# A change to a kernel

A Trainium2 kernel in raw Bass. Each change is traced through the code before it is run; then its result is given, and at the end why.

## The inputs

From the reference program:

~~~python
kernel_name = 'mk_seq_postln_d1_jaxref_r4_32d902'
_drawn_inputs = setup_inputs
def setup_inputs(seed: int=0):
    np.random.seed(seed)
    _w = jnp.asarray
    def _L0_attn_setup():
        import jax, jax.numpy as jnp
        import numpy as np
        B, N, D_IN, D_OUT, HEADS = (4, 1024, 256, 256, 16)
        D_HEAD = D_OUT // HEADS
        key = jax.random.key(seed)
        ks = jax.random.split(key, 5)
        x = jax.random.normal(ks[0], (B, N, D_IN), dtype=jnp.float32)
        s_in = 1.0 / np.sqrt(D_IN)
        s_out = 1.0 / np.sqrt(D_OUT)
        Wq = jax.random.normal(ks[1], (D_IN, D_OUT), dtype=jnp.float32) * s_in
        Wk = jax.random.normal(ks[2], (D_IN, D_OUT), dtype=jnp.float32) * s_in
        Wv = jax.random.normal(ks[3], (D_IN, D_OUT), dtype=jnp.float32) * s_in
        Wo = jax.random.normal(ks[4], (D_OUT, D_OUT), dtype=jnp.float32) * s_out
        bo = jnp.zeros((D_OUT,), dtype=jnp.float32)
        return {'x': x, 'Wq': Wq, 'Wk': Wk, 'Wv': Wv, 'Wo': Wo, 'bo': bo}
    _L0_attn_in = _L0_attn_setup()
    def _L0_ffn_setup():
        import jax, jax.numpy as jnp
        import numpy as np
        TOP_K = 2
        CAP_FACTOR = 1.25
        def _gelu(x):
            return 0.5 * x * (1.0 + jnp.tanh(jnp.sqrt(2.0 / jnp.pi) * (x + 0.044715 * x ** 3)))
        key = jax.random.key(seed)
        ks = jax.random.split(key, 6)
        B, S, D, F, E = (4, 512, 256, 1024, 8)
        return {'hidden_states': jax.random.normal(ks[0], (B, S, D), dtype=jnp.float32), 'wr': jax.random.normal(ks[1], (E, D), dtype=jnp.float32) * 0.02, 'w1': jax.random.normal(ks[2], (E, D, F), dtype=jnp.float32) * 0.02, 'b1': jnp.zeros((E, F), dtype=jnp.float32), 'w2': jax.random.normal(ks[3], (E, F, D), dtype=jnp.float32) * 0.02, 'b2': jnp.zeros((E, D), dtype=jnp.float32)}
    _L0_ffn_in = _L0_ffn_setup()
    _d = {'L0_attn_x': _L0_attn_in['x'], 'L0_attn_Wq': _L0_attn_in['Wq'], 'L0_attn_Wk': _L0_attn_in['Wk'], 'L0_attn_Wv': _L0_attn_in['Wv'], 'L0_attn_Wo': _L0_attn_in['Wo'], 'L0_attn_bo': _L0_attn_in['bo'], 'L0_ffn_wr': _L0_ffn_in['wr'], 'L0_ffn_w1': _L0_ffn_in['w1'], 'L0_ffn_b1': _L0_ffn_in['b1'], 'L0_ffn_w2': _L0_ffn_in['w2'], 'L0_ffn_b2': _L0_ffn_in['b2']}
    _x0 = _d['L0_attn_x']
    _d['L0_attn_x'] = jax.random.normal(jax.random.fold_in(jax.random.key(seed), 1), (16, 1024, 256), dtype=_x0.dtype)
    del _x0
    return _d
def setup_inputs(seed=0):
    import zlib
    import numpy as np
    out = dict(_drawn_inputs(seed))
    spreads = {'L0_attn_bo': (0.0, 0.1), 'L0_ffn_b1': (0.0, 0.306), 'L0_ffn_b2': (0.0, 0.1)}
    factors = {'L0_attn_Wq': 8.0, 'L0_attn_Wk': 8.0, 'L0_attn_Wv': 8.0, 'L0_attn_Wo': 8.0}
    for name, (base, spread) in spreads.items():
        noise = np.random.default_rng([zlib.crc32(name.encode()), seed]).standard_normal(out[name].shape)
        drawn = base * np.exp(spread * noise) if base else spread * noise
        out[name] = jnp.asarray(drawn.astype(out[name].dtype))
    for name, factor in factors.items():
        out[name] = (out[name] * factor).astype(out[name].dtype)
    return out
~~~

## The kernel

This version passes the check below. Parts that the changes do not touch are left out, as marked.

~~~python
import numpy as np
import concourse.bass as bass
from concourse import mybir
from contextlib import ExitStack
def build(nc, x, x_t, wq, wk, wv_t, wo, wo_t, bo, bo_t, wr_t, w1, b1_t, w2, b2, out):
    F = mybir.dt.float32
    R = mybir.dt.float32r
    I = mybir.dt.int32
    ALU = mybir.AluOpType
    ACT = mybir.ActivationFunctionType
    X = mybir.AxisListType.X
    NB, N, D = x.shape
    E, _, FF = w1.shape
    P = 128
    T = NB * N
    TILES = N // P
    PAIRS = TILES // 2
    DK = D // P
    FT = FF // P
    CAP = max(8, int(T * 2 // E * 1.25))
    SLOTS = E * CAP
    TCOLS = SLOTS // P
    BLK = 256
    UNITS = 4
    BT = BLK // P
# ... lines 26 to 28 left out
    EPS = 1e-5
    DROPPED = float(2 ** 23)
    assert FT == 2 * UNITS and CAP % BLK == 0 and NB % 2 == 0 and E % 2 == 0 and TILES == 8 and DK == 2 and FT == 8
# ... lines 32 to 41 stand in the diff
    with outer:
        def sem(name):
            return outer.enter_context(nc.semaphore(name))
        def sems(name, n):
            return [sem(f"{name}{i}") for i in range(n)]
        apart = sem("apart")
        def wait_apart(eng, which, value):
            eng.wait_ge(which, value)
            eng.sem_inc(apart, 1)
        def keep(name, shape, dt=F):
            return outer.enter_context(nc.sbuf_tensor(name, shape, dt))
# ... lines 53 to 67 left out
        with ExitStack() as phase:
            def sb(name, shape, dt=F):
                return phase.enter_context(nc.sbuf_tensor(name, shape, dt))
            def ps(name, shape):
                return phase.enter_context(nc.psum_tensor(name, shape, F))
            DX = D + E
# ... lines 74 to 94 left out
            zk, zq = sb("zk", [P, 2, DK]), sb("zq", [P, 2, TILES])
            rzk, rzq = sb("rzk", [P, DK]), sb("rzq", [P, TILES])
# ... lines 97 to 102 stand in the diff
            second = sb("second", [P, TILES, E])
            eq = sb("eq", [P, TILES, E])
            score = sb("score", [P, TILES, E])
            pick = sb("pick", [P, 2, TILES, E])
# ... lines 107 to 113 left out
            late = sb("late", [P, TILES, E])
            slot_f, slot_i = sb("slot_f", [P, 2, TILES]), sb("slot_i", [P, 2, TILES], I)
            slot_p, slot_c = sb("slot_p", [P, 2, TILES], I), sb("slot_c", [P, 2, TILES], I)
            gap, gap_exp = sb("gap", [P, TILES]), sb("gap_exp", [P, TILES])
            gate_sum = sb("gate_sum", [P, TILES])
# ... lines 119 to 128 stand in the diff
            early_in = x1_sb[1][:, :, :].rearrange("p t d -> p (t d)")
            wv_in = late_in[:, 0:DK * D].rearrange("p (k d) -> p k d", k=DK)
# ... lines 131 to 148 left out
            pads_made, pads_stored = sem("pads_made"), sem("pads_stored")
# ... lines 150 to 156 left out
            g_hi_done, g_lo_done = sem("g_hi_done"), sem("g_lo_done")
            m_ready, m_raw_done, m_hi_done, m_lo_done = sem("m_ready"), sem("m_raw_done"), sem("m_hi_done"), sem("m_lo_done")
            o_ready, r_done, stats_done, mean_done = sem("o_ready"), sem("r_done"), sem("stats_done"), sem("mean_done")
            norm_step, norm_ready = sem("norm_step"), sem("norm_ready")
            x1_done, x1_stored = sem("x1_done"), sems("x1_stored", 2)
            mask_ready, rank_ready = sem("mask_ready"), sem("rank_ready")
# ... lines 163 to 168 stand in the diff
            def batches(eng, body, peeled=1):
                for pair in range(peeled):
                    for u in range(2):
                        body(pair, u, pair == 0 and u == 0, False)
                with eng.Fori(peeled, NB // 2 - 1) as pair:
                    for u in range(2):
                        body(pair, u, False, False)
                for u in range(2):
                    body(NB // 2 - 1, u, False, u == 1)
            block_a = phase.enter_context(nc.Block())
            @block_a.sync
            def _(sp):
# ... lines 181 to 199 left out
                sp.wait_ge(xt_lo_done, 2)
# ... lines 201 to 234 stand in the diff
                count = [0]
                def made(ins):
                    count[0] += 1
                    ins.then_inc(const_step, 1)
                    pool.wait_ge(const_step, count[0])
# ... lines 240 to 252 left out
                made(nc.gpsimd.tensor_copy(slot_base[:, :], ints[:, 1, :]))
                made(nc.gpsimd.tensor_copy(slot_next[:, :], slot_base[:, :]))
                made(nc.gpsimd.tensor_scalar(slot_end[:, :], slot_base[:, :], float(CAP), None, ALU.add))
# ... lines 256 to 262 stand in the diff
                    wait_apart(pool, mean_done, b + 1)
                    nc.gpsimd.tensor_scalar(rstd[:, :], mean_var[:, :, 1], EPS, None, ALU.add).then_inc(norm_step, 1)
                    pool.wait_ge(norm_step, 3 * b + 1)
                    nc.gpsimd.tensor_tensor(rstd[:, :], rstd[:, :], minus_half[:, :], ALU.pow).then_inc(norm_step, 1)
                    pool.wait_ge(norm_step, 3 * b + 2)
# ... lines 268 to 273 stand in the diff
                        for c in range(2):
                            pool.indirect_dma_start(
# ... lines 276 to 289 stand in the diff
            @block_a.scalar
            def _(act):
                def split_xt_hi(b, u, first=False):
# ... lines 293 to 300 left out
                def q_softmax(b, u, j, x_free=None):
# ... lines 302 to 307 left out
                    nc.scalar.activation(x_raw[u][:, 2 * j:2 * j + 2, D:DX], q_ps[:, :, D:DX], ACT.Copy).then_inc(lx_done, 1)
                def normalize(b, u, half):
                    if half == 0:
                        act.wait_ge(norm_ready, b + 1)
                    for t in range(half * TILES // 2, (half + 1) * TILES // 2):
                        ins = nc.scalar.activation(x1_sb[u][:, t, 0:D], x1_sb[u][:, t, 0:D], ACT.Identity,
# ... lines 314 to 319 stand in the diff
                split_xt_hi(0, 0, True)
# ... lines 321 to 332 left out
                def body(pair, u, first, last):
# ... lines 334 to 360 left out
                        split_xt_hi(b + 2, u)
# ... lines 362 to 367 stand in the diff
                    if not first:
                        act.wait_ge(m_ready, b)
                    nc.scalar.activation(g_hi[:, :, :], g_sum, ACT.Copy).then_inc(g_hi_done, 1)
# ... lines 371 to 385 left out
                    if not first:
# ... lines 387 to 396 stand in the diff
                V = nc.vector
# ... lines 398 to 438 left out
                for i in range(DK):
# ... lines 440 to 446 stand in the diff
                        ins.then_inc(route_step, 1)
                        state["k"] += 1
                        dve.wait_ge(route_step, ROUTE_STEPS * b + state["k"])
# ... lines 450 to 474 left out
                    def address(pair, scattered):
                        both = slot[:, :, :].rearrange("p (a t) e -> p a t e", a=1).broadcast_to([P, 2, TILES, E])
                        step(V.tensor_tensor(pick[:, :, :, :], pick[:, :, :, :], both, ALU.mult))
                        step(V.tensor_reduce(slot_f[:, :, :], pick[:, :, :, :], X, ALU.add))
                        step(V.tensor_copy(slot_i[:, :, :], slot_f[:, :, :]))
# ... lines 480 to 491 stand in the diff
                        V.tensor_tensor(gate[:, 1, :], gap_exp[:, :], gate[:, 0, :], ALU.mult).then_inc(slots_ready, 1)
                        assert state["k"] == ROUTE_STEPS, state["k"]
                    return choose, scale_gap, ranked, place, address, gates
                def split_weights_lo(half):
                    part = slice(half * W1, (half + 1) * W1)
                    dve.wait_ge(w_hi_done, half + 1)
                    V.tensor_tensor(w_lo[0][:, part], w_raw[:, part], w_hi[0][:, part].bitcast(F), ALU.subtract).then_inc(w_split, 1)
                def statistics(b, u):
                    for t in range(TILES):
                        V.bn_stats(stats[:, t, :], x1_sb[u][:, t, 0:D]).then_inc(stats_done, 1)
                    wait_apart(dve, stats_done, TILES * (b + 1))
                    for t in range(TILES):
                        ins = V.bn_aggr(mean_var[:, t, :], stats[:, t, :])
                    ins.then_inc(mean_done, 1)
                def body(pair, u, first, last):
# ... lines 507 to 550 left out
                    def qt(j):
                        dve.wait_ge(qt_hi_done, PAIRS * b + j + 1)
                        V.tensor_tensor(qt_lo[:, j % 2, :], t_ps[:, j % 2, :], qt_hi[:, j % 2, :].bitcast(F),
                                        ALU.subtract).then_inc(qt_lo_done, 1)
                    def residual(j):
# ... lines 556 to 562 stand in the diff
                                                   ALU.mult, ALU.add).then_inc(r_done, 1)
# ... lines 564 to 770 left out
        with ExitStack() as phase:
            def sb(name, shape, dt=F):
                return phase.enter_context(nc.sbuf_tensor(name, shape, dt))
            def ps(name, shape):
# ... lines 775 to 785 stand in the diff
            h_lo = sb("h_lo", [P, UNITS, 2 * BLK], R)
# ... lines 787 to 798 stand in the diff
            y_raw_done, y_done, b2_loaded = sem("y_raw_done"), sem("y_done"), sem("b2_loaded")
            block_b = phase.enter_context(nc.Block())
            def blocks_of(eng, e):
                return (eng.value_load(plan[0:1, bass.ds(e, 1)], min_val=4, max_val=BLOCKS),
# ... lines 803 to 815 stand in the diff
                sp.dma_start(table_in[:, :, :].rearrange("p c w -> p (c w)"), table_rows).then_inc(table_loaded, 16)
                sp.dma_start(b2_sb[:, :], b2.rearrange("(a e) d -> a (e d)", a=1).broadcast_to([P, E * D])).then_inc(b2_loaded, 16)
                with sp.Fori(0, E - 1) as e:
                    sp.wait_ge(w_split, 2 + 8 * 2 * e)
                    load_expert(sp, e + 1)
            @block_b.gpsimd
            def _(pool):
# ... lines 823 to 880 stand in the diff
                        for i in range(2):
                            half = h_ps[:, g, i * BLK:(i + 1) * BLK]
                            nc.scalar.activation(half, half, ACT.Gelu_apprx_tanh,
                                                 bias=b1_sb[:, bass.ds(e * FT + 2 * g + i, 1)]).then_inc(gelu_done, 1)
# ... lines 885 to 918 stand in the diff
                            dve.wait_ge(w_split, 3 + e * 16 + piece * 2)
                            V.tensor_tensor(w_lo[1 - eu][:, part], w_raw[:, part], w_hi[1 - eu][:, part].bitcast(F),
                                            ALU.subtract).then_inc(w_split, 1)
                    wait_apart(dve, h_used, (n + 1) * UNITS)
                    V.tensor_tensor(y_raw[:, :, :], y_ps[:, :, :],
                                    b2_sb[:, bass.ds(e * D, D)].rearrange("p (a d) -> p a d", a=1).broadcast_to([P, BT, D]),
                                    ALU.add).then_inc(y_raw_done, 1)
# ... lines 926 to 941 stand in the diff
                    pe.wait_ge(gathered, 16 * BT * (n + 1))
# ... lines 943 to 950 left out
                def body(n, e, eu):
# ... lines 952 to 985 left out
                    down(1)
# ... lines 987 to 1066 stand in the diff
    from concourse.bass_utils import run_bass_kernel_spmd
    x = np.ascontiguousarray(L0_attn_x)
    NB, N, D = x.shape
    P, TILES = 128, N // 128
    E, FF = L0_ffn_b1.shape
# ... lines 1072 to 1088 left out
~~~

## The check

Each version is built for the chip and then run in the instruction-level simulator with its race detector on. The run must end, and the outputs must be finite and agree with the reference within bounds. A version can fail by a data race, a semaphore race, a deadlock, NaN or inf, wrong values, a read of memory that it has not written, or a refusal by the build. The simulator fills memory that was never written with NaN and refuses most reads of bytes that still belong to an earlier tile. The race detector takes semaphore waits and drains, with what follows from them, as order. Queue order serves between TensorE's matmuls and transposes, except in the row-tile case below; on another engine it does not order a compute instruction's write after an earlier compute instruction's read, whatever the distance. It also counts as data races, when nothing orders them, two engines on one PSUM bank and 32-partition quadrant, reads included; two matmuls from different row tiles of one tiling mode into one bank and quadrant; and two Pool instructions in which different Q7 cores both read or both write the same 16 partitions, the cores being counted from each operand's start partition. A wait on an engine's compute instruction covers its earlier compute instructions. Most reads of SBUF or PSUM bytes last written under another tensor's name are refused, padding included.

## Change 1, to the kernel above

~~~diff
--- before.py
+++ after.py
@@ -32,10 +32,10 @@
     x_rows = x.rearrange("b (p t) d -> b p (t d)", t=TILES)
     xt_rows = x_t.rearrange("b (k p) n -> b p k n", p=P)
     x1_dram = nc.dram_tensor("x1_rows", (T + BLK, D), F, kind="Internal").ap()
-    acc_dram = nc.dram_tensor("sum_rows", (T + BLK, D), F, kind="Internal").ap()
-    table_dram = nc.dram_tensor("slot_table", (SLOTS, 2), I, kind="Internal").ap()
+    EW = 4
+    table_dram = nc.dram_tensor("slot_table", (SLOTS, EW), I, kind="Internal").ap()
     x1_store = x1_dram[0:T, :].rearrange("(b p t) d -> b p (t d)", p=P, t=TILES)
-    acc_store = acc_dram[0:T, :].rearrange("(b p t) d -> b p (t d)", p=P, t=TILES)
+    out_dram = out.rearrange("b n d -> (b n) d")
     out_store = out.rearrange("b (p t) d -> b p (t d)", t=TILES)
     table_rows = table_dram.rearrange("(p c) w -> p (c w)", p=P)
     outer = ExitStack()
@@ -97,6 +97,8 @@
             stats = sb("stats", [P, TILES, 6])
             mean_var = sb("mean_var", [P, TILES, 2])
             rstd, nshift = sb("rstd", [P, TILES]), sb("nshift", [P, TILES])
+            again = [sb(f"again{i}", [P, TILES]) for i in range(2)]
+            alone = sb("alone", [P, TILES, D])
             minus_half = sb("minus_half", [P, TILES])
             tri_f, ones_f = sb("tri_f", [P, P]), sb("ones_f", [P, P])
             ident_r, tri_r, ones_r = sb("ident_r", [P, P], R), sb("tri_r", [P, P], R), sb("ones_r", [P, P], R)
@@ -119,10 +121,11 @@
             order_w = sb("order_w", [P, E])
             ints = sb("ints", [P, 2, E], I)
             where = [sb(f"where{i}", [P, 2, TILES], I) for i in range(2)]
-            entry = [sb(f"entry{i}", [P, 2, TILES, 2], I) for i in range(2)]
+            entry = [sb(f"entry{i}", [P, 2, TILES, EW], I) for i in range(2)]
+            leads = sb("leads", [P, 2, TILES], I)
             blocks_f = sb("blocks_f", [P, 2 * E + 1])
             counts = sb("counts", [P, E])
-            pad_entries = sb("pad_entries", [P, TCOLS, 2], I)
+            pad_entries = sb("pad_entries", [P, TCOLS, EW], I)
             zero_rows = sb("zero_rows", [P, D])
             warm = sb("warm", [P, 1])
             late_in = x1_sb[0][:, :, :].rearrange("p t d -> p (t d)")
@@ -163,6 +166,8 @@
             gap_ready, gap_exp_done = sem("gap_ready"), sem("gap_exp_done")
             route_step, slots_ready = sem("route_step"), sem("slots_ready")
             entries_written = sems("entries_written", 2)
+            again_step = sem("again_step")
+            again_done, alone_done, alone_stored = sem("again_done"), sem("alone_done"), sem("alone_stored")
             const_step = sem("const_step")
             w_hi_done = sem("w_hi_done")
             plan_step = sem("plan_step")
@@ -201,34 +206,41 @@
                 load_xt(2)
                 sp.wait_ge(pads_made, 2)
                 sp.dma_start(table_rows, pad_entries[:, :, :].rearrange("p c w -> p (c w)")).then_inc(pads_stored, 16)
-                for rows_dram in (x1_dram, acc_dram):
-                    for t in range(BT):
-                        sp.dma_start(rows_dram[T + t * P:T + (t + 1) * P, :], zero_rows[:, :]).then_inc(pads_stored, 16)
+                for t in range(BT):
+                    sp.dma_start(x1_dram[T + t * P:T + (t + 1) * P, :], zero_rows[:, :]).then_inc(pads_stored, 16)
                 load_expert(sp, 0)
                 sp.dma_start(b1_sb[:, :], b1_t).then_inc(bias_loaded, 16)
                 sp.wait_ge(xt_lo_done, 3)
                 load_xt(3)
+                def store_alone(b):
+                    sp.wait_ge(alone_done, b + 1)
+                    sp.dma_start(out_store[b], alone[:, :, :].rearrange("p t d -> p (t d)")).then_inc(alone_stored, 16)
                 def body(pair, u, x_left=True, xt_left=True):
                     b = pair * 2 + u
                     if x_left:
                         sp.wait_ge(r_done, (b + 1) * TILES)
                         load_x(b + 2, u)
+                    if not (isinstance(pair, int) and pair == 0 and u == 0):
+                        store_alone(b - 1)
                     if xt_left:
                         sp.wait_ge(xt_lo_done, b + 4)
                         load_xt(b + 4)
                     sp.wait_ge(x1_done, b + 1)
-                    for rows in (x1_store, acc_store):
-                        sp.dma_start(rows[b].rearrange("p (t d) -> p t d", d=D), x1_sb[u][:, :, 0:D]).then_inc(x1_stored[u], 16)
-                with sp.Fori(0, NB // 2 - 2) as pair:
+                    sp.dma_start(x1_store[b].rearrange("p (t d) -> p t d", d=D), x1_sb[u][:, :, 0:D]).then_inc(x1_stored[u], 16)
+                for u in range(2):
+                    body(0, u)
+                with sp.Fori(1, NB // 2 - 2) as pair:
                     for u in range(2):
                         body(pair, u)
                 for u in range(2):
                     body(NB // 2 - 2, u, xt_left=False)
                 for u in range(2):
                     body(NB // 2 - 1, u, x_left=False, xt_left=False)
+                store_alone(NB - 1)
                 for u in range(2):
-                    sp.wait_ge(x1_stored[u], 32 * (NB // 2))
-                sp.wait_ge(pads_stored, 16 * (1 + 2 * BT))
+                    sp.wait_ge(x1_stored[u], 16 * (NB // 2))
+                sp.wait_ge(alone_stored, 16 * NB)
+                sp.wait_ge(pads_stored, 16 * (1 + BT))
                 sp.wait_ge(bias_loaded, 16)
             @block_a.gpsimd
             def _(pool):
@@ -256,7 +268,9 @@
                 nc.gpsimd.memset(minus_half[:, :], -0.5).then_inc(consts_made, 1)
                 nc.gpsimd.memset(zero_rows[:, :], 0.0).then_inc(pads_made, 1)
                 made(nc.gpsimd.memset(pad_entries[:, :, :], 0))
-                nc.gpsimd.iota(pad_entries[:, :, 0].rearrange("p (a t) -> p a t", t=BT), pattern=[[0, TCOLS // BT], [P, BT]], base=T, channel_multiplier=1).then_inc(pads_made, 1)
+                for w in range(2):
+                    made(nc.gpsimd.iota(pad_entries[:, :, w].rearrange("p (a t) -> p a t", t=BT), pattern=[[0, TCOLS // BT], [P, BT]], base=T, channel_multiplier=1))
+                nc.gpsimd.memset(leads[:, :, :], 0).then_inc(pads_made, 1)
                 def norm_chain(b):
                     if not (isinstance(b, int) and b == 0):
                         pool.wait_ge(x1_done, b)
@@ -268,6 +282,16 @@
                     nc.gpsimd.tensor_tensor(nshift[:, :], mean_var[:, :, 0], rstd[:, :], ALU.mult).then_inc(norm_step, 1)
                     wait_apart(pool, norm_step, 3 * b + 3)
                     nc.gpsimd.tensor_scalar(nshift[:, :], nshift[:, :], -1.0, None, ALU.mult).then_inc(norm_ready, 1)
+                def norm_again(b, u):
+                    if not (isinstance(b, int) and b < 2):
+                        pool.wait_ge(alone_done, b - 1)
+                    nc.gpsimd.tensor_tensor(again[u][:, :], mean_var[:, :, 1], rstd[:, :], ALU.mult).then_inc(again_step, 1)
+                    pool.wait_ge(again_step, 3 * b + 1)
+                    nc.gpsimd.tensor_tensor(again[u][:, :], again[u][:, :], rstd[:, :], ALU.mult).then_inc(again_step, 1)
+                    wait_apart(pool, again_step, 3 * b + 2)
+                    nc.gpsimd.tensor_scalar(again[u][:, :], again[u][:, :], EPS, None, ALU.add).then_inc(again_step, 1)
+                    pool.wait_ge(again_step, 3 * b + 3)
+                    nc.gpsimd.tensor_tensor(again[u][:, :], again[u][:, :], minus_half[:, :], ALU.pow).then_inc(again_done, 1)
                 def scatter(b, u):
                     wait_apart(pool, slots_ready, b + 1)
                     for t in range(TILES):
@@ -276,14 +300,16 @@
                                 out=table_dram, out_offset=bass.IndirectOffsetOnAxis(ap=where[u][:, c, t:t + 1], axis=0),
                                 in_=entry[u][:, c, t, :], in_offset=None,
                                 bounds_check=SLOTS - 1, oob_is_err=False).then_inc(entries_written[u], 16)
-                pool.wait_ge(pads_stored, 16 * (1 + 2 * BT))
+                pool.wait_ge(pads_stored, 16 * (1 + BT))
                 def body(pair, u, first, last):
                     b = pair * 2 + u
                     if not first:
                         norm_chain(b - 1)
+                        norm_again(b - 1, 1 - u)
                         scatter(b - 1, 1 - u)
-                batches(pool, body)
+                batches(pool, body, peeled=2)
                 norm_chain(NB - 1)
+                norm_again(NB - 1, 1)
                 scatter(NB - 1, 1)
                 for u in range(2):
                     pool.wait_ge(entries_written[u], 16 * 2 * TILES * (NB // 2))
@@ -314,6 +340,13 @@
                                                    bias=nshift[:, t:t + 1], scale=rstd[:, t:t + 1])
                     if half:
                         ins.then_inc(x1_done, 1)
+                def renormalize(b, u):
+                    act.wait_ge(again_done, b + 1)
+                    if not (isinstance(b, int) and b == 0):
+                        act.wait_ge(alone_stored, 16 * b)
+                    for t in range(TILES):
+                        ins = nc.scalar.activation(alone[:, t, :], x1_sb[u][:, t, 0:D], ACT.Copy, scale=again[u][:, t:t + 1])
+                    ins.then_inc(alone_done, 1)
                 def gate_exp(b):
                     act.wait_ge(gap_ready, b + 1)
                     nc.scalar.activation(gap_exp[:, :], gap[:, :], ACT.Exp).then_inc(gap_exp_done, 1)
@@ -362,6 +395,8 @@
                     kt_out(3)
                     if more:
                         q_softmax(b + 1, 1 - u, 1)
+                    if not first and not (isinstance(b, int) and b == 1):
+                        renormalize(b - 2, u)
                     if not first:
                         gate_exp(b - 1)
                     act.wait_ge(kt_used, PAIRS * (b + 1))
@@ -387,10 +422,13 @@
                         normalize(b - 1, 1 - u, 1)
                     if more:
                         k_softmax(b + 1, 1 - u, 1)
-                batches(act, body)
+                batches(act, body, peeled=2)
                 gate_exp(NB - 1)
                 for half in range(2):
                     normalize(NB - 1, 1, half)
+                renormalize(NB - 2, 0)
+                act.wait_ge(x1_done, NB)
+                renormalize(NB - 1, 1)
                 nc.scalar.activation(warm[:, :], rstd[:, 0:1], ACT.Gelu_apprx_tanh)
             @block_a.vector
             def _(dve):
@@ -440,7 +478,7 @@
                     V.tensor_tensor(wvo_lo[:, i, :], m_ps[i], wvo_hi[:, i, :].bitcast(F), ALU.subtract).then_inc(wvo_split, 1)
                 over_tiles = lambda a: a.rearrange("p (a e) -> p a e", a=1).broadcast_to([P, TILES, E])
                 over_experts = lambda a: a.rearrange("p (t a) -> p t a", a=1).broadcast_to([P, TILES, E])
-                ROUTE_STEPS = 23
+                ROUTE_STEPS = 25
                 def router(b, u, state):
                     logit = x1_sb[u][:, :, D:DX]
                     def step(ins):
@@ -480,12 +518,21 @@
                         V.tensor_scalar(slot_p[:, :, :], slot_i[:, :, :], P - 1, None, ALU.bitwise_and)
                         step(V.tensor_scalar(slot_c[:, :, :], slot_i[:, :, :], P.bit_length() - 1, None,
                                              ALU.arith_shift_right))
+                        V.tensor_tensor(leads[:, 0, :], slot_i[:, 1, :], slot_i[:, 0, :], ALU.is_ge)
+                        step(V.tensor_tensor(leads[:, 1, :], slot_i[:, 0, :], slot_i[:, 1, :], ALU.is_ge))
                         if scattered:
                             dve.wait_ge(entries_written[u], 16 * 2 * TILES * pair)
-                            V.tensor_scalar(entry[u][:, :, :, 0], entry[u][:, :, :, 0], 2 * N, None, ALU.add)
+                            step(V.tensor_scalar(entry[u][:, :, :, 0], entry[u][:, :, :, 0], 2 * N, None, ALU.add))
+                        else:
+                            state["k"] += 1
+                            V.tensor_copy(late[:, 0, :], slot_f[:, 0, :]).then_inc(route_step, 1)
+                        V.scalar_tensor_tensor(entry[u][:, :, :, 1], leads[:, :, :], DROPPED, entry[u][:, :, :, 0], ALU.mult, ALU.add)
+                        for c in range(2):
+                            V.scalar_tensor_tensor(entry[u][:, c, :, 3].bitcast(F), slot_f[:, 1 - c, :], DROPPED, leads[:, c, :],
+                                                   ALU.is_ge, ALU.is_ge)
                         V.scalar_tensor_tensor(where[u][:, :, :], slot_p[:, :, :], float(TCOLS), slot_c[:, :, :], ALU.mult, ALU.add)
                     def gates():
-                        gate = entry[u][:, :, :, 1].bitcast(F)
+                        gate = entry[u][:, :, :, 2].bitcast(F)
                         dve.wait_ge(gap_exp_done, b + 1)
                         step(V.tensor_scalar(gate_sum[:, :], gap_exp[:, :], 1.0, None, ALU.add))
                         step(V.reciprocal(gate[:, 0, :], gate_sum[:, :]))
@@ -556,7 +603,8 @@
                         if j == 0:
                             dve.wait_ge(lx_done, PAIRS * (b + 1))
                             if not (isinstance(pair, int) and pair == 0):
-                                dve.wait_ge(x1_stored[u], 32 * pair)
+                                dve.wait_ge(x1_stored[u], 16 * pair)
+                                dve.wait_ge(alone_done, b - 1)
                         for t in (2 * j, 2 * j + 1):
                             dve.wait_ge(o_ready, TILES * b + t + 1)
                             V.scalar_tensor_tensor(x1_sb[u][:, t, :], y_at[t % 2], rzq[:, t:t + 1], x_raw[u][:, t, :],
@@ -775,11 +823,14 @@
                 return phase.enter_context(nc.psum_tensor(name, shape, F))
             w_hi[1] = sb("w_hi1", [P, 2 * DK * FF], R)
             w_lo[1] = sb("w_lo1", [P, 2 * DK * FF], R)
-            table_in = sb("table_in", [P, TCOLS, 2], I)
-            table = sb("table", [P, BT + TCOLS + BT, 2], I)
-            pick_idx = sb("pick_idx", [P, BT], I)
-            put_idx = sb("put_idx", [P, BT], I)
-            put_gate = sb("put_gate", [P, BT])
+            table_in = sb("table_in", [P, TCOLS, EW], I)
+            table = sb("table", [P, BT + TCOLS + BT, EW], I)
+            pick_idx, base_idx, put_idx = (sb(f"{n}_idx", [P, BT], I) for n in ("pick", "base", "put"))
+            put_gate, put_last, put_part = (sb(f"put_{n}", [P, BT]) for n in ("gate", "last", "part"))
+            stats = sb("stats_b", [P, BT, 6])
+            mean_var = sb("mean_var_b", [P, BT, 2])
+            rstd, mean, minus_half = sb("rstd_b", [P, BT]), sb("mean_b", [P, BT]), sb("minus_half_b", [P, BT])
+            sb("spare", [P, 16])
             rows = sb("rows", [P, BT, D])
             xt_hi, xt_lo = sb("bt_hi", [P, DK, BLK], R), sb("bt_lo", [P, DK, BLK], R)
             h_hi = sb("h_hi", [P, UNITS, 2 * BLK], R)
@@ -787,12 +838,17 @@
             b2_sb = sb("b2_sb", [P, E * D])
             y_raw = sb("y_raw", [P, BT, D])
             y = sb("y", [P, BT, D])
+            x1_next = sb("x1_next", [P, BT, D])
+            base = sb("base", [P, BT, D])
             h_ps = ps("h_ps", [P, UNITS, 2 * BLK])
             y_ps = ps("y_ps", [P, BT, D])
             t_ps = ps("tb_ps", [P, 2 * BLK])
             table_loaded, table_padded = sem("table_loaded"), sem("table_padded")
             idx_ready, gathered = sem("idx_ready"), sem("gathered")
-            put_ready, added = sem("put_ready"), sem("added")
+            put_ready, put_done = sem("put_ready"), sem("put_done")
+            next_done, base_done, base_loaded = sem("next_done"), sem("base_done"), sem("base_loaded")
+            var_done, root_done = sem("var_done"), sem("root_done")
+            sum_step, base_ready, last_ready, put_idx_ready = sem("sum_step"), sem("base_ready"), sem("last_ready"), sem("put_idx_ready")
             xt_ready, bt_hi_done, bt_lo_done = sem("xt_ready"), sem("bt_hi_done"), sem("bt_lo_done")
             h_ready, gelu_done, h_hi_done, h_lo_done, h_used = (
                 sem("h_ready"), sem("gelu_done"), sem("h_hi_done"), sem("h_lo_done"), sem("h_used"))
@@ -803,13 +859,15 @@
                         eng.value_load(plan[0:1, bass.ds(e + E, 1)], min_val=0, max_val=(E - 1) * BLOCKS))
             def all_blocks(eng):
                 return eng.value_load(plan[0:1, 2 * E:2 * E + 1], min_val=4 * E, max_val=E * BLOCKS)
-            def experts(eng, body, between=None):
+            def experts(eng, body, between=None, first_body=None):
                 with eng.Fori(0, E // 2) as half:
                     for eu in range(2):
                         if between is not None:
                             between(half, eu)
                         blocks, before = blocks_of(eng, half * 2 + eu)
-                        with eng.Fori(0, blocks) as block:
+                        if first_body is not None:
+                            first_body(before, half * 2 + eu, eu)
+                        with eng.Fori(0 if first_body is None else 1, blocks) as block:
                             body(before + block, half * 2 + eu, eu)
             @block_b.sync
             def _(sp):
@@ -823,58 +881,99 @@
                 G = nc.gpsimd
                 G.memset(table[:, 0:BT, :], 0).then_inc(table_padded, 1)
                 G.memset(table[:, BT + TCOLS:, :], 0).then_inc(table_padded, 1)
-                pool.wait_ge(table_padded, 2)
-                G.iota(table[:, 0:BT, 0], pattern=[[P, BT]], base=T, channel_multiplier=1).then_inc(table_padded, 1)
-                G.iota(table[:, BT + TCOLS:, 0].rearrange("p (a t) -> p a t", t=BT), pattern=[[0, 1], [P, BT]], base=T, channel_multiplier=1).then_inc(table_padded, 1)
-                pool.wait_ge(table_padded, 4)
+                G.memset(minus_half[:, :], -0.5).then_inc(table_padded, 1)
+                pool.wait_ge(table_padded, 3)
+                for w in range(2):
+                    G.iota(table[:, 0:BT, w], pattern=[[P, BT]], base=T, channel_multiplier=1).then_inc(table_padded, 1)
+                    G.iota(table[:, BT + TCOLS:, w].rearrange("p (a t) -> p a t", t=BT), pattern=[[0, 1], [P, BT]], base=T, channel_multiplier=1).then_inc(table_padded, 1)
+                pool.wait_ge(table_padded, 7)
                 pool.wait_ge(table_loaded, 16)
                 EC = CAP // P
                 G.tensor_copy(table[:, BT:BT + EC, :], table_in[:, 0:EC, :]).then_inc(table_padded, 1)
-                pool.wait_ge(table_padded, 5)
+                pool.wait_ge(table_padded, 8)
+                def column(n, w):
+                    return table[:, bass.ds(n * BT, BT), w]
                 def gather(n):
-                    G.tensor_copy(pick_idx[:, :], table[:, bass.ds(n * BT + BT, BT), 0]).then_inc(idx_ready, 1)
+                    G.tensor_copy(pick_idx[:, :], column(n + 1, 0)).then_inc(idx_ready, 1)
                     wait_apart(pool, idx_ready, n + 1)
                     for t in range(BT):
                         pool.indirect_dma_start(
                             out=rows[:, t, :], out_offset=None, in_=x1_dram,
                             in_offset=bass.IndirectOffsetOnAxis(ap=pick_idx[:, t:t + 1], axis=0)).then_inc(gathered, 16)
-                def put(n):
-                    pool.wait_ge(added, 16 * BT * n + 16)
-                    G.tensor_copy(put_idx[:, :], table[:, bass.ds(n * BT, BT), 0])
-                    G.tensor_copy(put_gate[:, :], table[:, bass.ds(n * BT, BT), 1].bitcast(F)).then_inc(put_ready, 1)
-                    pool.wait_ge(y_done, n + 1)
-                    wait_apart(pool, put_ready, n + 1)
+                def root(n):
+                    pool.wait_ge(var_done, n + 1)
+                    G.tensor_tensor(rstd[:, :], rstd[:, :], minus_half[:, :], ALU.pow).then_inc(root_done, 1)
+                def take_up_sums(n):
+                    pool.wait_ge(base_done, n + 1)
+                    G.tensor_copy(base_idx[:, :], column(n + 1, 1)).then_inc(base_ready, 1)
+                    wait_apart(pool, base_ready, n + 1)
                     for t in range(BT):
                         pool.indirect_dma_start(
-                            out=acc_dram, out_offset=bass.IndirectOffsetOnAxis(ap=put_idx[:, t:t + 1], axis=0),
-                            in_=y[:, t, :], in_offset=None, compute_op=ALU.add).then_inc(added, 16)
+                            out=base[:, t, :], out_offset=None, in_=out_dram,
+                            in_offset=bass.IndirectOffsetOnAxis(ap=base_idx[:, t:t + 1], axis=0),
+                            bounds_check=T - 1, oob_is_err=False).then_inc(base_loaded, 16)
+                def scalars(n):
+                    G.tensor_copy(put_gate[:, :], column(n, 2).bitcast(F))
+                    G.tensor_copy(put_last[:, :], column(n, 3).bitcast(F)).then_inc(last_ready, 1)
+                    wait_apart(pool, last_ready, n + 1)
+                    G.tensor_scalar(put_part[:, :], put_last[:, :], -1.0, 1.0, ALU.mult, ALU.add).then_inc(put_ready, 1)
+                def put(n, more=True):
+                    pool.wait_ge(put_done, 16 * BT * n + 16)
+                    G.tensor_copy(put_idx[:, :], column(n, 0)).then_inc(put_idx_ready, 1)
+                    pool.wait_ge(y_done, n + 1)
+                    if more:
+                        scalars(n + 1)
+                    wait_apart(pool, put_idx_ready, n + 1)
+                    for t in range(BT):
+                        pool.indirect_dma_start(
+                            out=out_dram, out_offset=bass.IndirectOffsetOnAxis(ap=put_idx[:, t:t + 1], axis=0),
+                            in_=y[:, t, :], in_offset=None,
+                            bounds_check=T - 1, oob_is_err=False).then_inc(put_done, 16)
                 G.tensor_copy(put_idx[:, :], table[:, 0:BT, 0]).then_inc(table_padded, 1)
                 pool.wait_ge(y_raw_done, 1)
-                wait_apart(pool, table_padded, 6)
+                wait_apart(pool, table_padded, 9)
                 pool.indirect_dma_start(
-                    out=acc_dram, out_offset=bass.IndirectOffsetOnAxis(ap=put_idx[:, 0:1], axis=0),
-                    in_=y_raw[:, 0, :], in_offset=None, compute_op=ALU.add).then_inc(added, 16)
+                    out=out_dram, out_offset=bass.IndirectOffsetOnAxis(ap=put_idx[:, 0:1], axis=0),
+                    in_=y_raw[:, 0, :], in_offset=None,
+                    bounds_check=T - 1, oob_is_err=False).then_inc(put_done, 16)
                 gather(0)
+                scalars(0)
                 for e in range(1, E):
                     before = pool.value_load(plan[0:1, E + e:E + e + 1], min_val=4 * e, max_val=e * BLOCKS)
                     G.tensor_copy(table[:, bass.ds(before * BT + BT, EC), :],
                                   table_in[:, e * EC:(e + 1) * EC, :]).then_inc(table_padded, 1)
-                    pool.wait_ge(table_padded, 6 + e)
+                    pool.wait_ge(table_padded, 9 + e)
+                def first_body(n, e, eu):
+                    pool.wait_ge(next_done, n + 1)
+                    gather(n + 1)
+                    root(n)
+                    put(n)
+                    pool.wait_ge(put_done, 16 * BT * (n + 1) + 16)
+                    take_up_sums(n)
                 def body(n, e, eu):
-                    pool.wait_ge(xt_ready, n + 1)
+                    pool.wait_ge(next_done, n + 1)
                     gather(n + 1)
+                    take_up_sums(n)
+                    root(n)
                     put(n)
-                experts(pool, body)
+                experts(pool, body, first_body=first_body)
                 total = all_blocks(pool)
-                put(total)
-                pool.wait_ge(added, 16 * BT * (total + 1) + 16)
+                root(total)
+                put(total, False)
+                pool.wait_ge(put_done, 16 * BT * (total + 1) + 16)
                 pool.wait_ge(gathered, 16 * BT * (total + 1))
             @block_b.scalar
             def _(act):
                 def split_hi(n):
                     act.wait_ge(xt_ready, n + 1)
                     nc.scalar.activation(xt_hi[:, :, :].rearrange("p k n -> p (k n)"), t_ps[:, :], ACT.Copy).then_inc(bt_hi_done, 1)
+                def keep_rows(n):
+                    if not (isinstance(n, int) and n == 0):
+                        act.wait_ge(base_done, n)
+                    act.wait_ge(gathered, 16 * BT * (n + 1))
+                    nc.scalar.activation(x1_next[:, :, :], rows[:, :, :], ACT.Copy).then_inc(next_done, 1)
                 split_hi(0)
+                keep_rows(0)
                 def body(n, e, eu):
                     for g in range(UNITS):
                         wait_apart(act, h_ready, n * UNITS + g + 1)
@@ -885,34 +984,77 @@
                         act.wait_ge(gelu_done, n * FT + 2 * g + 2)
                         nc.scalar.activation(h_hi[:, g, :], h_ps[:, g, :], ACT.Copy).then_inc(h_hi_done, 1)
                     split_hi(n + 1)
+                    keep_rows(n + 1)
                 experts(act, body)
             @block_b.vector
             def _(dve):
                 V = nc.vector
+                V.memset(base[:, :, :], 0.0)
                 V.memset(y_raw[:, :, :], 0.0).then_inc(y_raw_done, 1)
                 def split_lo(n):
                     dve.wait_ge(bt_hi_done, n + 1)
                     V.tensor_tensor(xt_lo[:, :, :].rearrange("p k n -> p (k n)"), t_ps[:, :],
                                     xt_hi[:, :, :].rearrange("p k n -> p (k n)").bitcast(F), ALU.subtract).then_inc(bt_lo_done, 1)
-                def scale_y(n):
+                STEPS = 6
+                def add_up(n):
                     dve.wait_ge(y_raw_done, n + 1)
                     dve.wait_ge(put_ready, n + 1)
+                    if not (isinstance(n, int) and n == 0):
+                        dve.wait_ge(base_loaded, 16 * BT * n)
                     for t in range(BT):
-                        ins = V.tensor_scalar(y[:, t, :], y_raw[:, t, :], put_gate[:, t:t + 1], None, ALU.mult)
+                        ins = V.scalar_tensor_tensor(y_raw[:, t, :], y_raw[:, t, :], put_gate[:, t:t + 1], base[:, t, :],
+                                                     ALU.mult, ALU.add)
+                    ins.then_inc(sum_step, 1)
+                def next_base(n):
+                    dve.wait_ge(sum_step, STEPS * n + 1)
+                    dve.wait_ge(next_done, n + 1)
+                    V.tensor_copy(base[:, :, :], x1_next[:, :, :]).then_inc(base_done, 1)
+                def spread(n):
+                    dve.wait_ge(sum_step, STEPS * n + 1)
+                    for t in range(BT):
+                        ins = V.bn_stats(stats[:, t, :], y_raw[:, t, :])
+                    ins.then_inc(sum_step, 1)
+                    wait_apart(dve, sum_step, STEPS * n + 2)
+                    for t in range(BT):
+                        ins = V.bn_aggr(mean_var[:, t, :], stats[:, t, :])
+                    ins.then_inc(sum_step, 1)
+                    dve.wait_ge(sum_step, STEPS * n + 3)
+                    V.tensor_scalar(rstd[:, :], mean_var[:, :, 1], EPS, None, ALU.add).then_inc(var_done, 1)
+                    V.tensor_tensor(mean[:, :], mean_var[:, :, 0], put_last[:, :], ALU.mult).then_inc(sum_step, 1)
+                def factors(n):
+                    dve.wait_ge(root_done, n + 1)
+                    V.tensor_tensor(rstd[:, :], rstd[:, :], put_last[:, :], ALU.mult).then_inc(sum_step, 1)
+                    dve.wait_ge(sum_step, STEPS * n + 5)
+                    V.tensor_tensor(rstd[:, :], rstd[:, :], put_part[:, :], ALU.add).then_inc(sum_step, 1)
+                def finish_rows(n):
+                    dve.wait_ge(sum_step, STEPS * n + 6)
+                    dve.wait_ge(put_done, 16 * BT * n + 16)
+                    for t in range(BT):
+                        ins = V.tensor_scalar(y[:, t, :], y_raw[:, t, :], mean[:, t:t + 1], rstd[:, t:t + 1], ALU.subtract, ALU.mult)
                     ins.then_inc(y_done, 1)
                 split_lo(0)
                 dve.wait_ge(b2_loaded, 16)
                 CH = 2 * DK * FF // 8
-                def body(n, e, eu, turn=None):
+                def body(n, e, eu, turn=None, split=False):
+                    late = turn == 1
+                    if not late:
+                        add_up(n)
+                        next_base(n)
                     for g in range(UNITS):
                         dve.wait_ge(h_hi_done, n * UNITS + g + 1)
                         V.tensor_tensor(h_lo[:, g, :], h_ps[:, g, :], h_hi[:, g, :].bitcast(F), ALU.subtract).then_inc(h_lo_done, 1)
-                        if g == 1:
-                            scale_y(n)
+                        if late and g == 1:
+                            add_up(n)
+                            next_base(n)
+                        if g == (2 if late else 0):
+                            spread(n)
+                        if g == (3 if late else 1):
+                            factors(n)
+                            finish_rows(n)
                         if g == UNITS - 1:
                             split_lo(n + 1)
-                        if turn is not None:
-                            piece = turn * UNITS + g
+                        if split and turn != 1 and (g >= 1 if turn != 3 else g >= 2):
+                            piece = {0: 0, 2: 3, 3: 6}[turn] + g - (1 if turn != 3 else 2)
                             part = slice(piece * CH, (piece + 1) * CH)
                             dve.wait_ge(w_loaded, 32 * (e + 2))
                             V.tensor_copy(w_hi[1 - eu][:, part], w_raw[:, part]).then_inc(w_split, 1)
@@ -926,16 +1068,20 @@
                 def expert(half, eu, last):
                     e = half * 2 + eu
                     blocks, before = blocks_of(dve, e)
-                    for turn in range(2):
-                        body(before + turn, e, eu, None if last else turn)
-                    with dve.Fori(2, blocks) as block:
+                    for turn in range(4):
+                        body(before + turn, e, eu, turn, not last)
+                    with dve.Fori(4, blocks) as block:
                         body(before + block, e, eu)
                 with dve.Fori(0, E // 2 - 1) as half:
                     for eu in range(2):
                         expert(half, eu, False)
                 expert(E // 2 - 1, 0, False)
                 expert(E // 2 - 1, 1, True)
-                scale_y(all_blocks(dve))
+                total = all_blocks(dve)
+                add_up(total)
+                spread(total)
+                factors(total)
+                finish_rows(total)
             @block_b.tensor
             def _(pe):
                 def transpose_rows(n):
@@ -987,80 +1133,6 @@
                     down(2)
                     down(3)
                 experts(pe, body, between)
-        with ExitStack() as phase:
-            RING = 4
-            s_in = [phase.enter_context(nc.sbuf_tensor(f"s_in{i}", [P, TILES, D], F)) for i in range(RING)]
-            s_out = [phase.enter_context(nc.sbuf_tensor(f"s_out{i}", [P, TILES, D], F)) for i in range(RING)]
-            stats = phase.enter_context(nc.sbuf_tensor("stats_c", [P, RING, TILES, 6], F))
-            mean_var = phase.enter_context(nc.sbuf_tensor("mean_var_c", [P, RING, TILES, 2], F))
-            rstd = phase.enter_context(nc.sbuf_tensor("rstd_c", [P, RING, TILES], F))
-            nshift = phase.enter_context(nc.sbuf_tensor("nshift_c", [P, RING, TILES], F))
-            minus_half = phase.enter_context(nc.sbuf_tensor("minus_half_c", [P, TILES], F))
-            s_loaded, s_stored = sems("s_loaded", RING), sems("s_stored", RING)
-            half_made, stats_done, mean_done = sem("half_made"), sem("stats_done_c"), sem("mean_done_c")
-            norm_step, norm_ready, s_done = sem("norm_step_c"), sem("norm_ready_c"), sem("s_done")
-            block_c = phase.enter_context(nc.Block())
-            @block_c.sync
-            def _(sp):
-                def load(b, r):
-                    sp.dma_start(s_in[r][:, :, :].rearrange("p t d -> p (t d)"), acc_store[b]).then_inc(s_loaded[r], 16)
-                def store(b, r):
-                    sp.wait_ge(s_done, b + 1)
-                    sp.dma_start(out_store[b], s_out[r][:, :, :].rearrange("p t d -> p (t d)")).then_inc(s_stored[r], 16)
-                for r in range(RING):
-                    load(r, r)
-                with sp.Fori(0, NB // RING - 1) as turn:
-                    for r in range(RING):
-                        store(turn * RING + r, r)
-                        load(turn * RING + r + RING, r)
-                for r in range(RING):
-                    store(NB - RING + r, r)
-                for r in range(RING):
-                    sp.wait_ge(s_stored[r], 16 * (NB // RING))
-            @block_c.vector
-            def _(dve):
-                with dve.Fori(0, NB // RING) as turn:
-                    for r in range(RING):
-                        b = turn * RING + r
-                        dve.wait_ge(s_loaded[r], 16 * (turn + 1))
-                        for t in range(TILES):
-                            nc.vector.bn_stats(stats[:, r, t, :], s_in[r][:, t, :]).then_inc(stats_done, 1)
-                        wait_apart(dve, stats_done, TILES * (b + 1))
-                        for t in range(TILES):
-                            ins = nc.vector.bn_aggr(mean_var[:, r, t, :], stats[:, r, t, :])
-                        ins.then_inc(mean_done, 1)
-            @block_c.gpsimd
-            def _(pool):
-                G = nc.gpsimd
-                G.memset(minus_half[:, :], -0.5).then_inc(half_made, 1)
-                pool.wait_ge(half_made, 1)
-                with pool.Fori(0, NB // RING) as turn:
-                    for r in range(RING):
-                        b = turn * RING + r
-                        wait_apart(pool, mean_done, b + 1)
-                        G.tensor_scalar(rstd[:, r, :], mean_var[:, r, :, 1], EPS, None, ALU.add).then_inc(norm_step, 1)
-                        pool.wait_ge(norm_step, 3 * b + 1)
-                        G.tensor_tensor(rstd[:, r, :], rstd[:, r, :], minus_half[:, :], ALU.pow).then_inc(norm_step, 1)
-                        pool.wait_ge(norm_step, 3 * b + 2)
-                        G.tensor_tensor(nshift[:, r, :], mean_var[:, r, :, 0], rstd[:, r, :], ALU.mult).then_inc(norm_step, 1)
-                        wait_apart(pool, norm_step, 3 * b + 3)
-                        G.tensor_scalar(nshift[:, r, :], nshift[:, r, :], -1.0, None, ALU.mult).then_inc(norm_ready, 1)
-            @block_c.scalar
-            def _(act):
-                def body(turn, r):
-                    b = turn * RING + r
-                    act.wait_ge(norm_ready, b + 1)
-                    if not isinstance(turn, int):
-                        act.wait_ge(s_stored[r], 16 * turn)
-                    for t in range(TILES):
-                        ins = nc.scalar.activation(s_out[r][:, t, :], s_in[r][:, t, :], ACT.Identity,
-                                                   bias=nshift[:, r, t:t + 1], scale=rstd[:, r, t:t + 1])
-                    ins.then_inc(s_done, 1)
-                for r in range(RING):
-                    body(0, r)
-                with act.Fori(1, NB // RING) as turn:
-                    for r in range(RING):
-                        body(turn, r)
 def kernel(L0_attn_x, L0_attn_Wq, L0_attn_Wk, L0_attn_Wv, L0_attn_Wo, L0_attn_bo,
            L0_ffn_wr, L0_ffn_w1, L0_ffn_b1, L0_ffn_w2, L0_ffn_b2):
     import concourse.bacc as bacc
~~~

### Trace

Step 1, the hunks in order.
- `acc_dram` goes; table rows widen from 2 to `EW = 4` words; `out_dram` views `out` as rows.
- SBUF gains `again[2]`, `alone`, `leads`, wider `entry` and `pad_entries`; semaphores `again_step`, `again_done`, `alone_done`, `alone_stored`.
- SP: one x1 store per batch (`x1_stored` by 16), `store_alone(b-1)`, pads awaited at 16*(1+BT).
- Pool A: two iotas on pads, `memset(leads)`, `norm_again`, `peeled=2`.
- ACT A: `renormalize(b-2, u)`, tail calls, `peeled=2`.
- DVE A: `ROUTE_STEPS` 25, `leads`, entry words 1 and 3, gate in word 2, residual waits on `alone_done`.
- Block B: `base`, `x1_next`, statistics and factor tiles; Pool gains `root`, `take_up_sums`, `scalars`, a plain-write `put`, `first_body`; ACT gains `keep_rows`; DVE gains `add_up`, `next_base`, `spread`, `factors`, `finish_rows`; weight split over turns 0, 2, 3.
- Block C is removed.

Step 2, table words. Does the routing arithmetic hold? `leads[:,0]` is slot1 >= slot0, `leads[:,1]` the reverse. Word 1 is leads*2^23 + row, below 2^24, so exact in fp32. Word 3 is (other >= DROPPED) >= leads: a leader with a live partner gives 0 >= 1 = 0; a leader with a dropped partner gives 1; a follower gives 1. A leader's base index exceeds T-1 and is skipped, leaving x1 in `base`; a follower reads the partial sum. That is the intended sum.

Step 3, route steps. 23 grows by the `leads` step and by one step in either branch of `if scattered`: the else branch adds `state["k"] += 1` and increments `route_step` once. 25 agrees.

Step 4, SP and ACT in phase A. Can the alone path lock? ACT body b runs `renormalize(b-2)`, waiting `alone_stored` at 16*(b-2), which is store_alone(b-3) in SP body b-2, which needs renormalize(b-3) in ACT body b-1. For b=2 the batch index is a Python int 0 and the wait is skipped. At the tail, renormalize(NB-2) waits 16*(NB-2), and renormalize(NB-1) waits 16*(NB-1), supplied by SP body NB-1. Each store's wait precedes only later work; no cycle shows.

Step 5, `mean_var`. `norm_again(b-1)` on Pool reads `mean_var` after the instruction that increments `norm_ready`. The next writer is DVE, `V.bn_aggr(mean_var[:, t, :], ...)` in `statistics(b)`, whose printed waits are only its own `stats_done`. DVE's new wait in residual(b), `alone_done >= b - 1`, reaches renormalize(b-2) and so norm_again(b-2), one batch short. A `norm_ready` wait would not cover the later read. The call site of `statistics` is left out; placed in body b after residual(b), nothing printed orders this pair. Placed after residual(b+1)'s wait it would be covered. This stays a probable race, not certain.

Step 6, `leads`. Pool's `memset(leads)` increments `pads_made`, which SP waits on; DVE first writes it in address for batch 0. The DVE waits ahead of that are left out, so this stays open.

Step 7, block B start. Pool issues the first put: `out=out_dram ... in_=y_raw[:, 0, :] ... .then_inc(put_done, 16)`. It follows `pool.wait_ge(y_raw_done, 1)`, so its read of zeroed `y_raw` is ordered after the memset. Next come `gather(0)` and `scalars(0)`. `scalars(0)` copies `put_gate` and `put_last`, waits `last_ready >= 1`, and increments `put_ready` to 1. No wait on `put_done` stands between. The first one is in `put(0)`: `pool.wait_ge(put_done, 16 * BT * n + 16)` = 16.

Step 8, who next writes `y_raw`? DVE in body(before+0), turn 0, calls `add_up(0)` at once. Its waits are `y_raw_done >= 1` (met by the memset), `put_ready >= 1` (met by `scalars(0)`), and, since `before` is a register value, `base_loaded >= 0`, which holds trivially. It then executes `V.scalar_tensor_tensor(y_raw[:, t, :], y_raw[:, t, :], ...)` in place; at t = 0 it writes exactly the bytes the first DMA reads.

Step 9, could another wait cover that DMA? Earlier DVE waits are `bt_hi_done >= 1` and `b2_loaded >= 16`. The first follows ACT, which follows `xt_ready`, which PE raises after `gathered >= 32`. `gathered` counts the two DMAs of `gather(0)`, issued after the put on the same Pool queue. The Trainium skill's page "DMA: Bandwidth & Descriptors" states that DMAs through one queue are not ordered and that only the full completion count means that all data landed. It also says that when a later descriptor of one queue on one SDMA engine completes, the earlier one there has finished reading. That might look like a closure; it speaks of one engine's queue, and whether the gathers' full count covers the put on all 16 engines is left open here. `gathered` does not count the put itself.

Step 10, what order did the old code have? Old `put(0)` waited `added >= 16` before incrementing `put_ready`, and `scale_y(0)` waited `put_ready >= 1` and wrote `y`, not `y_raw`. Moving the scalar copies to `scalars(0)`, ahead of any `put_done` wait, removed that edge, and `add_up` now writes the DMA's source. All indices of this put are T or more, so no destination row is written; the source operand `y_raw[:, 0, :]` is still the DMA's read. Only a model that omits source reads for skipped rows would miss the pair.

Step 11, the steady loop. `first_body(n)` puts block n-1, waits `put_done` at 16*BT*(n+1)+16, then takes up sums for block n, so an earlier expert's rows have landed. Within one expert the rows of two blocks differ. `finish_rows(n)` waits `put_done >= 16*BT*n+16` before rewriting `y`, so that buffer is guarded. `next_base(n)` waits its own sum step and `next_done`; the take-up waits `base_done`. Later rewrites of `y_raw` meet only engine readers, since later puts read `y`.

Step 12, progress at turn 1. `add_up(before+1)` at g == 1 needs `base_loaded` from `take_up_sums(before)`, which needs the put after `finish_rows(before)` at turn 0, g == 1. That is earlier on DVE, so no cycle. `sum_step` gives 1+1+1+1+2 = 6 per block, equal to `STEPS`.

Step 13, weighing. The fault in steps 7 to 10 rests on printed lines and arises for every schedule in a detector based on semaphores: a DMA read of `y_raw[:, 0, :]` and DVE's in-place write with no wait on `put_done` between. The `mean_var` pair of step 5 would be met earlier, in phase A, and is of the same kind. Values and progress look sound. The forecast is a data race.

Verdict before the run: it fails with a data race (chance of passing: 23 in 100).

### Result

The version failed with a data race.

~~~text
RaceCondition: Single-core race (core 0)
WRITE(mean_var) without proper synchronization with prior op READ(mean_var) which is Pool instruction #31, but this WRITE is only synchronized with Pool instructions through #30.
Prior Instruction I-242 :  PL TensorTensor out=[dt.float32@again0_set:[[8, 128], [1, 8]]] in=[dt.float32@mean_var_set+1:[[16, 128], [2, 8]], dt.float32@rstd_set:[[8, 128], [1, 8]]] op=AluOpType.mult  update:S[again_step]++1
Current Instruction I-1750 : DVE BNStatsAggregate out=[dt.float32@mean_var_set:[[16, 128], [1, 2]]] in=[dt.float32@stats_set:[[48, 128], [1, 6]]] 
~~~

## Trying a fix

Step 5 found this pair: Pool #31, I-242, is norm_again's mean_var read; DVE's bn_aggr, I-1750, is ordered only through #30. It needs again_step. Turn 1's finish_rows reads of y_raw lack waits likewise, and steps 7 to 10's y_raw DMA has no wait on put_done; both get one.

~~~diff
--- before.py
+++ after.py
@@ -547,4 +547,6 @@
                     for t in range(TILES):
                         V.bn_stats(stats[:, t, :], x1_sb[u][:, t, 0:D]).then_inc(stats_done, 1)
+                    if not (isinstance(b, int) and b == 0):
+                        dve.wait_ge(again_step, 3 * b - 2)
                     wait_apart(dve, stats_done, TILES * (b + 1))
                     for t in range(TILES):
@@ -938,4 +940,5 @@
                     bounds_check=T - 1, oob_is_err=False).then_inc(put_done, 16)
                 gather(0)
+                pool.wait_ge(put_done, 16)
                 scalars(0)
                 for e in range(1, E):
@@ -1062,4 +1065,5 @@
                             V.tensor_tensor(w_lo[1 - eu][:, part], w_raw[:, part], w_hi[1 - eu][:, part].bitcast(F),
                                             ALU.subtract).then_inc(w_split, 1)
+                    dve.wait_ge(y_done, n + 1)
                     wait_apart(dve, h_used, (n + 1) * UNITS)
                     V.tensor_tensor(y_raw[:, :, :], y_ps[:, :, :],
~~~

norm_again(b-1) raises again_step to 3*b-2 with its only mean_var read, so bn_aggr follows it; batch 0 has no predecessor. put_ready now follows the first put's 16, and y_done orders finish_rows before the next y_raw write. Every awaited increment comes from earlier work, so no cycle appears. The out_dram reads beside running puts and the left-out waits around leads and renormalize remain the risk. Chance of passing: 72 in 100.

The patched version passed the check.

The patched version ends in the check with no race reported; it was not run on a chip. The `again_step` wait cures the reported pair and gives up no part of the change; that no cycle arises rested on left-out lines, and the run ended. The `put_done` wait, possibly more order than needed, gives up overlap of the first put with `scalars(0)` and the later table copies.

## Why change 1 failed

Before the change, Pool's last `mean_var` reads lay inside `norm_chain`, ahead of the `norm_ready` increment. The change makes `norm_again` read `mean_var` after that increment, and the message shows the next `bn_aggr` ordered only through the Pool instruction before that read. The check's rule decides: only semaphore waits and drains, with what follows from them, order engines. The Trainium skill's architecture page agrees that engines run independently and unsynced access is a real hazard. A chip could give `again` the next batch's variance and wrong rows in `out`; not run.

The trace in hindsight. Step 5 found the reported pair and the one-batch shortfall, but left it "a probable race, not certain" because the `statistics` call site is left out; the message settles that doubt. Step 13 ranked it earliest yet rested the forecast mainly on steps 7 to 10.

Step 13 is too strong in "arises for every schedule in a detector based on semaphores". The failing run stopped at `mean_var`, and the patched version adds a wait for the first put, so neither run shows whether that pair would be reported. All its indices are at least T against a bound of T - 1, and whether a skipped row's source read counts is not shown; the chip side stays open too. Step 10's "Only a model that omits source reads for skipped rows would miss the pair" is too strong as well: within one ring a later packet's write comes after an earlier packet's read, so the gathers' increments behind this put may order its read where they share its ring. Step 6's doubt about `leads` is settled for the simulator.

Step 11 passes over the rewrite of `y_raw` as meeting "only engine readers". That is not enough, since DVE's own queue does not order a write after an earlier read. At turn 1 `finish_rows(n)` comes after the last `h_lo_done` increment of the block, so the printed lines of the failing version show no wait that covers its reads; the TensorE lines that lead to `h_used` are left out, so the fix's statement that these reads lack a wait rests on them. The message does not report this pair, and the patched version adds a wait for it.

To carry over. When a new instruction reads a shared buffer after the instruction whose semaphore released that buffer, check that a semaphore wait or a drain, or what follows from them, orders the next writer after the new last reader, and count which batch each existing wait really reaches.
